# Start-up of the projection stage: the first context pieces load through ScalarE's DMA queue, and VectorE takes over one of the first high-part copies

A Trainium2 kernel in raw Bass, reviewed for correctness before it was run.

## The reference

~~~python
import numpy as np
import jax
import jax.numpy as jnp
def _softmax(x, axis=-1):
    return jax.nn.softmax(x, axis=axis)
def _gelu(x):
    return jax.nn.gelu(x, approximate=True)
def _silu(x):
    return jax.nn.silu(x)
def _sigmoid(x):
    return jax.nn.sigmoid(x)
def _layernorm(x, axis=-1, eps=1e-05):
    m = jnp.mean(x, axis=axis, keepdims=True)
    v = jnp.var(x, axis=axis, keepdims=True)
    return (x - m) / jnp.sqrt(v + eps)
def _scatter_add(tgt, idx, src, axis=0):
    return tgt.at[idx].add(src)
def _segment_sum(src, seg, n):
    return jax.ops.segment_sum(src, seg, n)
kernel_name = 'mk_xattn_ffn_d1_seqx_r2_e8336a'
def setup_inputs(seed: int=0):
    np.random.seed(seed)
    _w = jnp.asarray
    def _rec_inputs():
        import jax
        import jax.numpy as jnp
        _rk = jax.random.key(seed)
        x = 7.22e-05 + 1 * jax.random.normal(jax.random.fold_in(_rk, 1), (8, 512, 512), jnp.float32)
        _lenS = 512 - jax.random.randint(jax.random.fold_in(_rk, 7), (8,), 0, max(1, 512 // 4) + 1, jnp.int32)
        _lenS2 = 512 - jax.random.randint(jax.random.fold_in(_rk, 8), (8,), 0, max(1, 512 // 4) + 1, jnp.int32)
        _ctx_1024P = jax.random.normal(jax.random.fold_in(_rk, 11), (8, 16, 512), jnp.float32)
        _ctx_1024c = jax.random.dirichlet(jax.random.fold_in(_rk, 511), 0.3 * jnp.ones((16,), jnp.float32), (8, 512))
        _ctx_1024t = jnp.einsum('bsk,bkd->bsd', _ctx_1024c, _ctx_1024P)
        _ctx_1024t = _ctx_1024t * jax.lax.rsqrt(jnp.mean(jnp.square(_ctx_1024t)) + 1e-12) * 0.953939
        ctx_1024 = 4.13588e-05 + 0.999923 * (_ctx_1024t + 0.3 * jax.random.normal(jax.random.fold_in(_rk, 611), (8, 512, 512), jnp.float32))
        fside_1x16xSxS2_0 = 7.48737e-07 + 0.100011 * jax.random.normal(jax.random.fold_in(_rk, 13), (1, 16, 512, 512), jnp.float32)
        _validS = jnp.arange(512)[None, :] < _lenS[:, None]
        _validS2 = jnp.arange(512)[None, :] < _lenS2[:, None]
        _causal = jnp.tril(jnp.ones((512, 512), dtype=bool))
        mask_Bx1xSxS2_ik1 = jnp.where(jnp.broadcast_to(_validS2[:, None, None, :], (8, 1, 512, 512)), 1, 0).astype(jnp.int32)
        return (x, ctx_1024, fside_1x16xSxS2_0, mask_Bx1xSxS2_ik1)
    x, ctx_1024, fside_1x16xSxS2_0, mask_Bx1xSxS2_ik1 = _rec_inputs()
    def _L0_xattn_setup():
        import jax, jax.numpy as jnp
        import numpy as np
        B, S, D, H = (4, 1024, 512, 16)
        DK = D // H
        def _split_heads(x):
            b, s, _ = x.shape
            return x.reshape(b, s, H, DK).transpose(0, 2, 1, 3)
        key = jax.random.key(seed)
        ks = jax.random.split(key, 14)
        scale = 1.0 / np.sqrt(D)
        inp = {'Q': jax.random.normal(ks[0], (B, S, D), jnp.float32), 'K': jax.random.normal(ks[1], (B, S, D), jnp.float32), 'V': jax.random.normal(ks[2], (B, S, D), jnp.float32), 'mask': jax.random.randint(ks[3], (B, 1, S, S), 0, 2, jnp.int32), 'attn_bias': jax.random.normal(ks[4], (1, H, S, S), jnp.float32) * 0.1, 'Wq': jax.random.normal(ks[5], (D, D), jnp.float32) * scale, 'bq': jnp.zeros((D,), jnp.float32), 'Wk': jax.random.normal(ks[6], (D, D), jnp.float32) * scale, 'bk': jnp.zeros((D,), jnp.float32), 'Wv': jax.random.normal(ks[7], (D, D), jnp.float32) * scale, 'bv': jnp.zeros((D,), jnp.float32), 'Wo': jax.random.normal(ks[8], (D, D), jnp.float32) * scale, 'bo': jnp.zeros((D,), jnp.float32)}
        return inp
    _L0_xattn_all = _L0_xattn_setup()
    _L0_xattn_in = {k: v for k, v in _L0_xattn_all.items() if k in ('Wq', 'bq', 'Wk', 'bk', 'Wv', 'bv', 'Wo', 'bo')}
    del _L0_xattn_all
    def _L0_ffn_setup():
        import jax, jax.numpy as jnp
        import numpy as np
        TAU = 10.0
        EPS = 1e-06
        TOP_K = 8
        def _layernorm(x, g, b):
            mu = jnp.mean(x, axis=-1, keepdims=True)
            var = jnp.var(x, axis=-1, keepdims=True)
            return (x - mu) * jax.lax.rsqrt(var + 1e-05) * g + b
        def _unit_rows(W):
            n = jnp.linalg.norm(W, axis=1, keepdims=True)
            return W / jnp.maximum(n, EPS)
        key = jax.random.key(seed)
        ks = jax.random.split(key, 5)
        D, NB, H = (512, 256, 2048)
        B, S = (4, 1024)
        x = jax.random.normal(ks[0], (B, S, D), dtype=jnp.float32)
        W1 = jax.random.normal(ks[1], (H, D), dtype=jnp.float32) * (1.0 / np.sqrt(D))
        W2 = jax.random.normal(ks[2], (D, H), dtype=jnp.float32) * (1.0 / np.sqrt(H))
        ln_g = jnp.ones((D,), jnp.float32)
        ln_b = jnp.zeros((D,), jnp.float32)
        router_W = jax.random.normal(ks[3], (NB, D), dtype=jnp.float32) * 0.01
        router_b = jnp.zeros((NB,), jnp.float32)
        raw_U = jax.random.normal(ks[4], (NB, D), dtype=jnp.float32) * 0.02
        raw_V = jax.random.normal(jax.random.fold_in(key, 7), (NB, D), dtype=jnp.float32) * 0.02
        gamma = jnp.ones((1, 1, D), jnp.float32) * 0.1
        return {'x': x, 'W1': W1, 'W2': W2, 'ln_g': ln_g, 'ln_b': ln_b, 'router_W': router_W, 'router_b': router_b, 'raw_U': raw_U, 'raw_V': raw_V, 'gamma': gamma}
    _L0_ffn_all = _L0_ffn_setup()
    _L0_ffn_in = {k: v for k, v in _L0_ffn_all.items() if k in ('W1', 'W2', 'ln_g', 'ln_b', 'router_W', 'router_b', 'raw_U', 'raw_V', 'gamma')}
    del _L0_ffn_all
    return {'x': x, 'ctx_1024': ctx_1024, 'fside_1x16xSxS2_0': fside_1x16xSxS2_0, 'mask_Bx1xSxS2_ik1': mask_Bx1xSxS2_ik1, 'L0_xattn_Wq': _L0_xattn_in['Wq'], 'L0_xattn_bq': _L0_xattn_in['bq'], 'L0_xattn_Wk': _L0_xattn_in['Wk'], 'L0_xattn_bk': _L0_xattn_in['bk'], 'L0_xattn_Wv': _L0_xattn_in['Wv'], 'L0_xattn_bv': _L0_xattn_in['bv'], 'L0_xattn_Wo': _L0_xattn_in['Wo'], 'L0_xattn_bo': _L0_xattn_in['bo'], 'L0_ffn_W1': _L0_ffn_in['W1'], 'L0_ffn_W2': _L0_ffn_in['W2'], 'L0_ffn_ln_g': _L0_ffn_in['ln_g'], 'L0_ffn_ln_b': _L0_ffn_in['ln_b'], 'L0_ffn_router_W': _L0_ffn_in['router_W'], 'L0_ffn_router_b': _L0_ffn_in['router_b'], 'L0_ffn_raw_U': _L0_ffn_in['raw_U'], 'L0_ffn_raw_V': _L0_ffn_in['raw_V'], 'L0_ffn_gamma': _L0_ffn_in['gamma']}
def reference(x, ctx_1024, fside_1x16xSxS2_0, mask_Bx1xSxS2_ik1, L0_xattn_Wq, L0_xattn_bq, L0_xattn_Wk, L0_xattn_bk, L0_xattn_Wv, L0_xattn_bv, L0_xattn_Wo, L0_xattn_bo, L0_ffn_W1, L0_ffn_W2, L0_ffn_ln_g, L0_ffn_ln_b, L0_ffn_router_W, L0_ffn_router_b, L0_ffn_raw_U, L0_ffn_raw_V, L0_ffn_gamma):
    import jax
    import jax.numpy as jnp
    def _L0_xattn_ref(Q, K, V, mask, attn_bias, Wq, bq, Wk, bk, Wv, bv, Wo, bo):
        import jax, jax.numpy as jnp
        import numpy as np
        B, S, D, H = (4, 1024, 512, 16)
        DK = D // H
        def _split_heads(x):
            b, s, _ = x.shape
            return x.reshape(b, s, H, DK).transpose(0, 2, 1, 3)
        q = _split_heads(Q @ Wq.T + bq)
        k = _split_heads(K @ Wk.T + bk)
        v = _split_heads(V @ Wv.T + bv)
        scores = jnp.einsum('bhqd,bhkd->bhqk', q, k) / jnp.sqrt(jnp.float32(DK))
        scores = jnp.where(mask == 0, jnp.float32(-1000000000.0), scores)
        scores = scores + attn_bias
        probs = jax.nn.softmax(scores, axis=-1)
        out = jnp.einsum('bhqk,bhkd->bhqd', probs, v)
        out = out.transpose(0, 2, 1, 3).reshape(Q.shape[0], Q.shape[1], D)
        return out @ Wo.T + bo
    def _L0_ffn_ref(x, W1, W2, ln_g, ln_b, router_W, router_b, raw_U, raw_V, gamma):
        import jax, jax.numpy as jnp
        import numpy as np
        TAU = 10.0
        EPS = 1e-06
        TOP_K = 8
        def _layernorm(x, g, b):
            mu = jnp.mean(x, axis=-1, keepdims=True)
            var = jnp.var(x, axis=-1, keepdims=True)
            return (x - mu) * jax.lax.rsqrt(var + 1e-05) * g + b
        def _unit_rows(W):
            n = jnp.linalg.norm(W, axis=1, keepdims=True)
            return W / jnp.maximum(n, EPS)
        B, S, D = x.shape
        x_flat = x.reshape(-1, D)
        r_raw = _layernorm(x_flat, ln_g, ln_b) @ router_W.T + router_b
        r = jnp.clip(r_raw, -TAU, TAU)
        alpha = jax.nn.softplus(r)
        phi, idx = jax.lax.top_k(alpha, TOP_K)
        S_sum = jnp.sum(phi, axis=-1, keepdims=True)
        Z = phi / (S_sum + EPS) * jnp.tanh(S_sum)
        U_sel = _unit_rows(raw_U)[idx]
        V_sel = _unit_rows(raw_V)[idx]
        h_lat = jnp.einsum('nd,nkd->nk', x_flat, U_sel)
        dyn = jnp.einsum('nk,nkd->nd', h_lat * Z, V_sel).reshape(B, S, D) * gamma
        static = (jax.nn.gelu(x_flat @ W1.T, approximate=False) @ W2.T).reshape(B, S, D)
        return static + dyn
    x = x + _L0_xattn_ref(_layernorm(x, axis=-1), ctx_1024, ctx_1024, mask_Bx1xSxS2_ik1, fside_1x16xSxS2_0, L0_xattn_Wq, L0_xattn_bq, L0_xattn_Wk, L0_xattn_bk, L0_xattn_Wv, L0_xattn_bv, L0_xattn_Wo, L0_xattn_bo)
    x = x + _L0_ffn_ref(_layernorm(x, axis=-1), L0_ffn_W1, L0_ffn_W2, L0_ffn_ln_g, L0_ffn_ln_b, L0_ffn_router_W, L0_ffn_router_b, L0_ffn_raw_U, L0_ffn_raw_V, L0_ffn_gamma)
    return x
_drawn_inputs = setup_inputs
def setup_inputs(seed=0):
    import zlib
    import numpy as np
    out = dict(_drawn_inputs(seed))
    spreads = {'L0_xattn_bq': (0.0, 0.443),
     'L0_xattn_bk': (0.0, 0.8),
     'L0_xattn_bv': (0.0, 0.1),
     'L0_xattn_bo': (0.0, 0.1),
     'L0_ffn_ln_g': (1.0, 0.6),
     'L0_ffn_ln_b': (0.0, 0.8),
     'L0_ffn_router_b': (0.0, 0.8),
     'L0_ffn_gamma': (0.10000000149011612, 0.6)}
    factors = {'fside_1x16xSxS2_0': 8.0, 'L0_ffn_router_W': 8.0, 'L0_ffn_raw_U': 8.0, 'L0_ffn_raw_V': 8.0}
    for name, (base, spread) in spreads.items():
        noise = np.random.default_rng([zlib.crc32(name.encode()), seed]).standard_normal(out[name].shape)
        drawn = base * np.exp(spread * noise) if base else spread * noise
        out[name] = jnp.asarray(drawn.astype(out[name].dtype))
    for name, factor in factors.items():
        out[name] = (out[name] * factor).astype(out[name].dtype)
    return out
~~~

## The kernel before

This version passed the check below.

Parts that the change does not touch are left out, as marked.

~~~python
from contextlib import ExitStack
import concourse.bass as bass
from concourse import mybir
P = 128
F32 = mybir.dt.float32
F32R = mybir.dt.float32r
I32 = mybir.dt.int32
ALU = mybir.AluOpType
ACT = mybir.ActivationFunctionType
AX_X = mybir.AxisListType.X
PASSES = ((0, 0), (0, 1), (1, 0))
B, S, D, H = 8, 512, 512, 16
DK = D // H
NT = S // P
NC = D // P
HG = P // DK
FF = 2048
NF = FF // P
NB = 256
NL = NB // P
LN_EPS = 1e-5
UNIT_EPS = 1e-6
TAU = 10.0
MASKED = 1.0e9
QSCALE = -1.0 / float(DK) ** 0.5
def build(nc, x, ctxT, bias, mask, WqT, bq, WkT, bk, WvT, bv, WoT, bo, W1T, W2T,
          ln_g, ln_b, rWT, rb, rawU, rawV, gamma, out):
    q_d, k_d = (nc.dram_tensor(n, (NC * B, P, S), F32, kind="Internal").ap() for n in ("q_d", "k_d"))
    v_d = nc.dram_tensor("v_d", (NC * B, S, P), F32, kind="Internal").ap()
    pos_d = nc.dram_tensor("pos_d", (B, S, S), F32, kind="Internal").ap()
    att_d = nc.dram_tensor("att_d", (NC * B, P, S), F32, kind="Internal").ap()
    wo_d = nc.dram_tensor("wo_d", (2, P, NC * D), F32, kind="Internal").ap()
    wf_d = nc.dram_tensor("wf_d", (NF, P, 4, D), F32, kind="Internal").ap()
    with ExitStack() as top:
        ident = top.enter_context(nc.sbuf_tensor("ident", [P, P], F32))
        ones = top.enter_context(nc.sbuf_tensor("ones", [P, P], F32))
        neg_half = top.enter_context(nc.sbuf_tensor("neg_half", [P, NT], F32))
        ahead = Ahead(nc, top)
        with ExitStack() as early:
            late = Late(nc, early)
            project(nc, ident, ones, neg_half, x, ctxT, mask, WqT, bq, WkT, bk, WvT, bv, W1T, W2T,
                    q_d, k_d, v_d, pos_d, wf_d, bias, WoT, wo_d, ahead, late)
            kept = Kept(nc, top)
            attend(nc, ident, bias, q_d, k_d, v_d, pos_d, att_d, x, wo_d, bo, rawU, rawV, kept, ahead, late)
        blend(nc, ident, ones, neg_half, x, att_d, ln_g, ln_b, rWT, rb, gamma, wf_d, kept, ahead, out)
class Ahead:
    def __init__(self, nc, stack):
        def sb(name, shape):
            return stack.enter_context(nc.sbuf_tensor("h_" + name, shape, F32))
# ... lines 50 to 52 left out
        self.qk_in = [stack.enter_context(nc.semaphore(f"h_qk_in{n}")) for n in range(NT)]
        self.bias_in = [stack.enter_context(nc.semaphore(f"h_bias_in{n}")) for n in range(NT)]
        self.pos_in, self.q_out, self.wf_out, self.nbm_pool = (
            stack.enter_context(nc.semaphore("h_" + n)) for n in ("pos_in", "q_out", "wf_out", "nbm_pool"))
class Late:
    def __init__(self, nc, stack):
        def sb(name, shape=(P, HG, S)):
            return stack.enter_context(nc.sbuf_tensor("l_" + name, list(shape), F32, side="right"))
# ... lines 61 to 65 left out
        self.ps = stack.enter_context(nc.psum_tensor("l_ps", [P, HG, S], F32))
        self.scored, self.summed, self.exped = (
            stack.enter_context(nc.semaphore("l_" + n)) for n in ("scored", "summed", "exped"))
class Kept:
    def __init__(self, nc, stack):
        def sb(name, shape, dt=F32):
            return stack.enter_context(nc.sbuf_tensor("k_" + name, shape, dt))
# ... lines 73 to 76 left out
        self.wo_in, self.lat_in, self.bo_in, self.x_in, self.att_in, self.xb_done = (
            stack.enter_context(nc.semaphore("k_" + n))
            for n in ("wo_in", "lat_in", "bo_in", "x_in", "att_in", "xb_done"))
        self.y_out = [stack.enter_context(nc.semaphore(f"k_y_out{n}")) for n in range(2)]
def tokens(ap):
    return ap.rearrange("(t p) n -> p t n", p=P)
def need(eng, semaphore, count):
# ... lines 84 to 87 left out
def behind(g, j, lag, steps, rounds):
    if j - lag >= 0:
        return None if isinstance(g, int) and g == rounds else (g, j - lag)
    return None if isinstance(g, int) and g == 0 else (g - 1, j - lag + steps)
def walk_rounds(eng, step, last, steps, rounds):
    for g in range(rounds):
# ... lines 94 to 97 left out
def project(nc, ident, ones, neg_half, x, ctxT, mask, WqT, bq, WkT, bk, WvT, bv, W1T, W2T,
            q_d, k_d, v_d, pos_d, wf_d, bias, WoT, wo_d, ahead, late):
    NPJ = 3 * NC
    NPB = 4
    with ExitStack() as ctx:
        def sb(name, shape, dt=F32):
            return ctx.enter_context(nc.sbuf_tensor("p_" + name, shape, dt))
        def sem(name):
            return ctx.enter_context(nc.semaphore("p_" + name))
        q_s = sb("q_s", [P, NC, S])
        wf_h, wf_l = sb("wf_h", [P, 2, 2, D], F32R), sb("wf_l", [P, 2, 2, D], F32R)
        x_raw, xn, k_s = late.tiles
        c_raw, m_raw, pos = late.bias
        w_h = [sb(f"w{n}_h", [P, NC, D], F32R) for n in "qkv"]
        w_l = [sb(f"w{n}_l", [P, NC, D], F32R) for n in "qkv"]
        xT_h, xT_l = sb("xT_h", [P, NC, S], F32R), sb("xT_l", [P, NC, S], F32R)
        cT_h, cT_l = sb("cT_h", [P, NC, S], F32R), sb("cT_l", [P, NC, S], F32R)
        v_s = sb("v_s", [P, NT, D])
        pos_min = sb("pos_min", [P, NT])
# ... lines 117 to 128 left out
        ps_j = ctx.enter_context(nc.psum_tensor("p_ps_j", [P, NPB, D], F32))
# ... lines 130 to 134 left out
        w_high, w_low = sem("w_high"), sem("w_low")
        piece_in = [sem(f"piece_in{c}") for c in range(NC)]
        piece_high, piece_low = sem("piece_high"), sem("piece_low")
        pos_done, min_done, fac_done, diag_done = sem("pos_done"), sem("min_done"), sem("fac_done"), sem("diag_done")
        stats_done, mv_done, var_done, rstd_done, xn_done = (
# ... lines 140 to 149 left out
        K_AT, V_AT, Q_AT = 0, NC, NC + NT
        NVQ = NT + NC
# ... lines 152 to 157 left out
        def _(sp):
            def load_weight(n):
                _, raw, loaded, source = staging[n]
                sp.dma_start(raw, tokens(source)).then_inc(loaded, 16)
            sp.sem_inc(pos_out, 16)
            sp.sem_inc(k_out, 16)
# ... lines 164 to 166 left out
            def load_x(b):
                sp.dma_start(x_raw[:, :, :], tokens(x[b])).then_inc(x_in, 16)
            def load_c(b):
                sp.dma_start(c_raw[:, :, :], tokens(ctxT[b])).then_inc(c_in, 16)
            def load_m(b):
                sp.dma_start(m_raw[:, :, :].bitcast(I32), tokens(mask[b])).then_inc(m_in, 16)
            def store_qk(b, src, dst, out):
                sp.dma_start(dst.rearrange("(c b) p n -> b p c n", c=NC)[b], src[:, :, :]).then_inc(out, 16)
# ... lines 175 to 190 left out
            def load_ahead(part):
                if part == 0:
                    sp.wait_ge(pos_out, 16 * (NT + 1))
                    sp.wait_ge(v_out, 16 * NC * (NT + 1))
                    sp.dma_start(ahead.pos[:, :, :], tokens(pos_d[0])).then_inc(ahead.pos_in, 16)
                    sp.dma_start(ahead.bias[:, :, :], bias[0, 0:HG, 0:P, :].rearrange("h p n -> p h n")) \
                        .then_inc(ahead.bias_in[0], 16)
                    sp.wait_ge(q_out, 16 * (NT + 1))
                    sp.wait_ge(k_out, 16 * (NT + 1))
                else:
                    for n in (2 * part - 2, 2 * part - 1):
                        sp.dma_start(ahead.q[:, n, :], q_d[n]).then_inc(ahead.qk_in[n], 16)
                        sp.dma_start(ahead.k[:, n, :], k_d[n]).then_inc(ahead.qk_in[n], 16)
            def body(b, more):
# ... lines 205 to 220 left out
                store_qk(b, k_s, k_d, k_out)
                sp.wait_ge(pos_done, b + 1)
                sp.dma_start(tokens(pos_d[b]), pos[:, :, :]).then_inc(pos_out, 16)
                if more:
                    load_m(b + 1)
                else:
                    load_bias(2)
                if b == 0:
                    sp.wait_ge(wo_low, 1)
                    store_wo()
                    load_ff(b)
                sp.wait_ge(bank_free, NPB + NVQ * b + NT)
                if not more:
                    sp.wait_ge(pos_out, 16 * (B + 1))
                    load_bias(3)
                for c in range(NC):
                    sp.dma_start(tokens(v_d[B * c + b]), v_s[:, :, c * P:(c + 1) * P]).then_inc(v_out, 16)
                if more:
                    sp.wait_ge(bank_free, NPB + NVQ * (b + 1))
                    store_qk(b, q_s, q_d, q_out)
                else:
                    for c in range(NC):
                        if c == NC // 2:
                            sp.wait_ge(wf_low, b + 1)
                            store_ff(b)
                        sp.wait_ge(bank_free, NPB + NVQ * b + NT + c + 1)
                        sp.dma_start(q_d[B * c + b], q_s[:, c, :]).then_inc(q_out, 16)
                if more:
                    sp.wait_ge(wf_low, b + 1)
                    store_ff(b)
            for c in range(NC):
                sp.dma_start(xn[:, c, :], tokens(WkT)[:, c, :]).then_inc(piece_in[c], 16)
                sp.dma_start(c_raw[:, c, :], tokens(ctxT[0])[:, c, :]).then_inc(piece_in[c], 16)
                if c == 1:
                    load_x(0)
            sp.dma_start(bq_c[:, :], bq).then_inc(small_in, 16)
            sp.dma_start(bk_c[:, :], bk).then_inc(small_in, 16)
            sp.dma_start(bv_r[:, :], bv.rearrange("(a n) -> a n", a=1).broadcast_to([P, D])).then_inc(small_in, 16)
            load_weight(0)
            load_weight(1)
            sp.wait_ge(w_low, NC)
            load_m(0)
            sp.dma_start(wf[:, :, :, :].rearrange("p f i n -> p (f i) n"), tokens(WoT)).then_inc(wo_in, 16)
            walk(sp, body)
            sp.wait_ge(pos_out, 16 * (B + 1))
            sp.wait_ge(k_out, 16 * (B + 1))
            sp.wait_ge(v_out, 16 * NC * (B + 1))
        @block.gpsimd
        def _(pool):
            pool.memset(ident[:, :], 0.0).then_inc(consts_zeroed, 1)
            pool.memset(ones[:, :], 1.0).then_inc(consts_made, 1)
            pool.memset(neg_half[:, :], -0.5).then_inc(consts_made, 1)
            pool.wait_ge(consts_zeroed, 1)
            pool.affine_select(out=ident[:, :], in_=ident[:, :], compare_op=ALU.not_equal, fill=1.0, base=0,
                               pattern=[[-1, P]], channel_multiplier=1).then_inc(consts_made, 1)
            pool.wait_ge(consts_made, 3)
            def mask_tiles():
                pool.wait_ge(ahead.pos_in, 16)
                pool.wait_ge(ahead.bias_in[0], 16)
                pool.wait_ge(xn_done, NT * B)
                pool.tensor_tensor(out=late.tiles[0][:, :, :], in0=ahead.pos[:, 0:1, :].broadcast_to([P, HG, S]),
                                   in1=ahead.bias[:, :, :], op=ALU.subtract).then_inc(ahead.nbm_pool, HG)
                pool.wait_ge(ahead.bias_in[1], 16)
                pool.wait_ge(x_turned, NC * B)
                pool.tensor_tensor(out=late.tiles[1][:, :, :], in0=ahead.pos[:, 1:2, :].broadcast_to([P, HG, S]),
                                   in1=late.bias[0][:, :, :], op=ALU.subtract).then_inc(ahead.nbm_pool, HG)
            def third_mask_tiles():
                pool.wait_ge(ahead.bias_in[2], 16)
                pool.wait_ge(k_out, 16 * (B + 1))
                pool.tensor_tensor(out=late.tiles[2][:, :, :], in0=ahead.pos[:, 2:3, :].broadcast_to([P, HG, S]),
                                   in1=late.bias[1][:, :, :], op=ALU.subtract).then_inc(ahead.nbm_pool, HG)
            def root(b):
                pool.wait_ge(var_done, b + 1)
                pool.tensor_tensor(out=rstd[:, :], in0=var_e[:, :], in1=neg_half[:, :], op=ALU.pow) \
                    .then_inc(rstd_done, 1)
            def body(b, more):
                if b != 1:
                    root(b)
                if b == 0:
                    pool.wait_ge(wo_high, 1)
                    pool.tensor_tensor(out=wf_l[:, :, :, :], in0=wf[:, :, :, :], in1=wf_h[:, :, :, :].bitcast(F32),
                                       op=ALU.subtract).then_inc(wo_low, 1)
                    root(1)
                if not more:
                    mask_tiles()
                pool.wait_ge(wf_high, b + 1)
                if b == 0:
                    pool.wait_ge(wo_out, 32)
                pool.tensor_tensor(out=wf_l[:, :, :, :], in0=wf[:, :, :, :], in1=wf_h[:, :, :, :].bitcast(F32),
                                   op=ALU.subtract).then_inc(wf_low, 1)
                if not more:
                    third_mask_tiles()
            walk(pool, body)
        @block.vector
        def _(dve):
            dve.sem_inc(bank_free, NPB)
            def pieces(first, end):
                for c in range(first, end):
                    dve.wait_ge(piece_high, 2 * c + 1)
                    dve.tensor_tensor(out=w_l[1][:, c, :], in0=xn[:, c, :], in1=w_h[1][:, c, :].bitcast(F32),
                                      op=ALU.subtract).then_inc(piece_low, 1)
                    dve.wait_ge(piece_high, 2 * c + 2)
                    dve.tensor_tensor(out=cT_l[:, c, :], in0=c_raw[:, c, :], in1=cT_h[:, c, :].bitcast(F32),
                                      op=ALU.subtract).then_inc(piece_low, 1)
            def weight_low(k):
                n, raw, _, _ = staging[k]
                for c in range(NC):
                    dve.wait_ge(w_high, NC * k + c + 1)
                    dve.tensor_tensor(out=w_l[n][:, c, :], in0=raw[:, c, :], in1=w_h[n][:, c, :].bitcast(F32),
                                      op=ALU.subtract).then_inc(w_low, 1)
            def values(b, first, end):
                for t in range(first, end):
                    n = V_AT + t
                    dve.wait_ge(projected, NPJ * b + n + 1)
                    if t == 0:
                        dve.wait_ge(v_out, 16 * NC * (b + 1))
                        if b == 0:
                            dve.wait_ge(small_in, 48)
                    dve.tensor_tensor(out=v_s[:, t, :], in0=ps_j[:, n % NPB, :], in1=bv_r[:, :], op=ALU.add) \
                        .then_inc(bank_free, 1)
            def context_low(b):
                dve.wait_ge(cT_high, b)
                dve.tensor_tensor(out=cT_l[:, :, :], in0=c_raw[:, :, :], in1=cT_h[:, :, :].bitcast(F32),
                                  op=ALU.subtract).then_inc(cT_low, 1)
            def first_minima():
                for i in range(HG):
                    dve.wait_ge(late.scored, i + 1)
                    dve.wait_ge(ahead.nbm_pool, HG)
                    gate(dve, passed)
                    dve.tensor_tensor_reduce(late.tiles[0][:, i:i + 1, :], late.ps[:, i:i + 1, :],
                                             late.tiles[0][:, i:i + 1, :], 1.0, 3.0e38, ALU.add, ALU.min,
                                             late.nmax[:, 0, i:i + 1]).then_inc(late.summed, 1)
            def body(b, more):
# ... lines 354 to 375 left out
                                      op=ALU.subtract).then_inc(xT_low, 1)
                if b == 0:
                    values(b, 0, 1)
                    weight_low(1)
                    values(b, 1, 2)
                    dve.wait_ge(w_low, 2 * NC)
                dve.wait_ge(m_in, 16 * b + 16)
                dve.wait_ge(pos_out, 16 * (b + 1))
                dve.tensor_scalar(pos[:, :, :], m_raw[:, :, :].bitcast(I32), 0.0, MASKED, ALU.is_equal, ALU.mult) \
                    .then_inc(pos_done, 1)
                dve.wait_ge(pos_done, b + 1)
                dve.tensor_reduce(pos_min[:, :], pos[:, :, :], AX_X, ALU.min).then_inc(min_done, 1)
                dve.wait_ge(min_done, b + 1)
                dve.tensor_scalar(q_fac[:, :], pos_min[:, :], 0.0, None, ALU.is_equal).then_inc(fac_done, 1)
                dve.wait_ge(fac_done, b + 1)
                for t in range(NT):
                    dve.tensor_scalar(fac_diag[:, t, :], ident[:, :], q_fac[:, t:t + 1], None, ALU.mult) \
                        .then_inc(diag_done, 1)
                values(b, 0 if b else 2, NT)
                if more:
                    context_low(b + 1)
                dve.wait_ge(fac_row_done, b + 1)
                for c in range(NC):
                    n = Q_AT + c
                    dve.wait_ge(projected, NPJ * b + n + 1)
                    if c == 0:
                        dve.wait_ge(q_out, 16 * (b + 1))
                    dve.scalar_tensor_tensor(out=q_s[:, c, :], in0=ps_j[:, n % NPB, :], scalar=bq_c[:, c:c + 1],
                                             in1=fac_row[:, :], op0=ALU.add, op1=ALU.mult) \
                        .then_inc(bank_free, 1)
                    if not more and c == 0:
                        first_minima()
            pieces(0, NC // 2)
            dve.wait_ge(consts_made, 3)
            dve.tensor_copy(ones_r[:, :], ones[:, :]).then_inc(diag_done, 1)
            walk(dve, body)
        @block.scalar
        def _(act):
            def weight_high(k):
                n, raw, loaded, _ = staging[k]
                act.wait_ge(loaded, 16)
                for c in range(NC):
                    act.activation(w_h[n][:, c, :], raw[:, c, :], ACT.Copy).then_inc(w_high, 1)
            def context_high(b):
                act.wait_ge(c_in, 16 * b)
                act.activation(cT_h[:, :, :], c_raw[:, :, :], ACT.Copy).then_inc(cT_high, 1)
            def body(b, more):
                if b == 0:
                    weight_high(0)
                act.wait_ge(k_out, 16 * (b + 1))
                for c in range(NC):
                    n = K_AT + c
                    act.wait_ge(projected, NPJ * b + n + 1)
                    act.activation(k_s[:, c, :], ps_j[:, n % NPB, :], ACT.Identity, bias=bk_c[:, c:c + 1]) \
                        .then_inc(k_done, 1)
                for c in range(NC):
                    act.wait_ge(x_turned, NC * b + c + 1)
                    act.activation(xT_h[:, c, :], ps_t[:, c, :], ACT.Copy).then_inc(xT_high, 1)
                if b == 0:
                    weight_high(1)
                    act.wait_ge(wo_in, 16)
                    act.activation(wf_h[:, :, :, :], wf[:, :, :, :], ACT.Copy).then_inc(wo_high, 1)
                if more:
                    act.wait_ge(projected, NPJ * b + V_AT + NT)
                    context_high(b + 1)
                act.wait_ge(fac_turned, b + 1)
                act.activation(fac_row[:, :], ps_t[:, 0, :], ACT.Copy, scale=QSCALE).then_inc(fac_row_done, 1)
                act.wait_ge(wf_in, 64 * (b + 1))
                act.wait_ge(wf_out, 64 * (b + 1))
                act.wait_ge(wo_out, 32)
                act.activation(wf_h[:, :, :, :], wf[:, :, :, :], ACT.Copy).then_inc(wf_high, 1)
                if not more:
                    for i in range(HG):
                        act.wait_ge(late.summed, i + 1)
                        act.activation(late.tiles[0][:, i, :], late.tiles[0][:, i, :], ACT.Exp, scale=-1.0,
                                       bias=late.nmax[:, 0, i:i + 1], accum_out=late.total[:, 0, 0, i:i + 1]) \
                            .then_inc(late.exped, 1)
            for c in range(NC):
                act.wait_ge(piece_in[c], 32)
                act.activation(w_h[1][:, c, :], xn[:, c, :], ACT.Copy).then_inc(piece_high, 1)
                act.activation(cT_h[:, c, :], c_raw[:, c, :], ACT.Copy).then_inc(piece_high, 1)
            act.wait_ge(small_in, 48)
            walk(act, body)
        @block.tensor
        def _(pe):
            pe.wait_ge(consts_made, 3)
            for _ in range(8):
                pe.matmul(ps_t[:, 0, 0:P], ones[:, :], ident[:, :], start=True, stop=True)
            def factors(b):
                pe.wait_ge(diag_done, NT * (b + 1) + 1)
                pe.wait_ge(xT_low, NC * b + 1)
                pe.matmul(ps_t[:, 0, :], ones_r[:, :], fac_diag[:, :, :].rearrange("p t n -> p (t n)"),
                          start=True, stop=True).then_inc(fac_turned, 1)
            def first_keys():
                for k in range(NC):
                    for f, (m, n) in enumerate(((0, 0), (1, 0), (0, 1))):
                        if m + n == 0:
                            pe.wait_ge(piece_high, 2 * k + 2)
                        else:
                            pe.wait_ge(piece_low, 2 * k + (1 if m else 2))
                        for c in range(NC):
                            if k == 0 and f == 0:
                                pe.wait_ge(bank_free, c + 1)
                            last = pe.matmul(ps_j[:, c, :], (w_h[1], w_l[1])[m][:, k, c * P:(c + 1) * P],
                                             (cT_h, cT_l)[n][:, k, :], start=k == 0 and f == 0,
                                             stop=k == NC - 1 and f == len(PASSES) - 1)
                            if k == NC - 1 and f == len(PASSES) - 1:
                                last.then_inc(projected, 1)
            def scores(qt):
                for i in range(HG):
                    rows = slice(i * DK, (i + 1) * DK)
                    pe.matmul(late.ps[:, i, :], ahead.q[rows, 0, qt * P:(qt + 1) * P], ahead.k[rows, 0, :],
                              start=True, stop=True).then_inc(late.scored, 1)
            def body(b, more):
                def product(n, pairs):
                    if n < V_AT:
                        pe.wait_ge(bank_free, NVQ * b + n + 1)
                    elif n < Q_AT:
                        pe.wait_ge(k_done, NC * b + n - V_AT + 1)
                    else:
                        pe.wait_ge(bank_free, NPB + NVQ * b + n - Q_AT + 1)
                    for k, (w, m) in enumerate(pairs):
# ... lines 498 to 505 left out
                if b == 0:
                    first_keys()
                else:
                    for c in range(NC):
                        product(K_AT + c, features((w_h[1], w_l[1]), (cT_h, cT_l), c))
                pe.wait_ge(xn_done, NT * (b + 1))
                for c in range(NC):
# ... lines 513 to 518 left out
                for t in range(NT):
                    ts = slice(t * P, (t + 1) * P)
                    product(V_AT + t, [(a[:, k, ts], w[:, k, :]) for k in range(NC)
                                       for a, w in ((cT_h, w_h[2]), (cT_h, w_l[2]), (cT_l, w_h[2]))])
                if b > 0:
                    factors(b)
# ... lines 525 to 538 left out
def attend(nc, ident, bias, q_d, k_d, v_d, pos_d, att_d, x, wo_d, bo, rawU, rawV, kept, ahead, late):
    NG = 4
    GQ = NT
    QR = NG * GQ
    TR = QR * HG
    ROUNDS = NC * B // NG
    NN = 4
    HALF = S // 2
    BANK = (0, 1, 0, 2)
    DVE_NBM = (1, 3, 5, 7, 9, 11)
    with ExitStack() as ctx:
        def sb(name, shape, dt=F32):
            return ctx.enter_context(nc.sbuf_tensor("a_" + name, shape, dt))
        def sem(name):
            return ctx.enter_context(nc.semaphore("a_" + name))
# ... lines 554 to 565 left out
        ps_t = ctx.enter_context(nc.psum_tensor("a_ps_t", [P, 3, S], F32))
        ps_o = ctx.enter_context(nc.psum_tensor("a_ps_o", [P, HALF], F32))
# ... lines 568 to 579 left out
        def pos_rows(j, qt, end):
            return ahead.pos[:, qt:end, :] if j == 0 else pos_more[:, j - 1, qt:end, :]
        def bias_rows(i, end, qt):
            return bias_rows_of[qt][:, i:end, :]
        def wait_bias(eng, hg, qt):
            eng.wait_ge(*((ahead.bias_in[qt], 16) if hg == 0 else (bias_in[qt], 16 * hg)))
        def lagged(g, j, lag):
            return behind(g, j, lag, QR, ROUNDS)
        def half_end(g, j, lag):
            at = lagged(g, j, lag)
            return at if at and at[1] % 2 == 1 else None
        def group(at):
            return NG * at[0] + at[1] // GQ
# ... lines 593 to 600 left out
        def dve_tiles(g, j, i):
            return sum(nbm_by_dve(gg, jj, HG - 1) for gg in range(g + 1) for jj in range(QR if gg < g else j)) \
                + nbm_by_dve(g, j, i)
        def pool_tiles(g, j, i):
# ... lines 605 to 609 left out
        def _(sp):
            def load_pos(g, j):
                sp.dma_start(pos_rows(j, 0, NT), tokens(pos_d[g % (B // NG) * NG + j])).then_inc(pos_in[j], 16)
            def load_qk(g, j):
                sp.dma_start(q[:, j, :], q_d[NG * g + j]).then_inc(qk_in[j], 16)
                sp.dma_start(k[:, j, :], k_d[NG * g + j]).then_inc(qk_in[j], 16)
            def load_v(g, j):
                sp.dma_start(v[:, j, :, :], tokens(v_d[NG * g + j])).then_inc(v_in[j], 16)
            def store(n, j):
                sp.wait_ge(y_done, 2 * n + 2)
                sp.dma_start(att_d[n], y[:, j % 2, :]).then_inc(y_out[j % 2], 16)
            def before(g, j):
                return (g, j - 1) if j else (g - 1, NG - 1)
            sp.sem_inc(y_out[0], 16)
            sp.sem_inc(y_out[1], 16)
# ... lines 625 to 641 left out
            for n in range(2):
                sp.dma_start(kept.wo[n][:, :, :].rearrange("p c n -> p (c n)").bitcast(F32), wo_d[n]).then_inc(kept.wo_in, 16)
            sp.dma_start(kept.x1[:, 0, :, :], tokens(x[0])).then_inc(kept.x_in, 16)
            sp.dma_start(kept.x1[:, 1, 0:NL, :], tokens(rawU)).then_inc(kept.lat_in, 16)
            sp.dma_start(kept.x1[:, 1, NL:2 * NL, :], tokens(rawV)).then_inc(kept.lat_in, 16)
            sp.dma_start(kept.bo_r[:, :], bo.rearrange("(a n) -> a n", a=1).broadcast_to([P, D])).then_inc(kept.bo_in, 16)
            round_of(0, True)
# ... lines 649 to 659 left out
        def _(pool):
# ... lines 661 to 664 left out
            def step(hg, g, j, half):
# ... lines 666 to 670 left out
                n = HG - nbm_by_dve(g, j, HG - 1)
                for first, end in ((0, n),) if g or j >= GQ else ((i, i + 1) for i in range(n)):
                    pool.wait_ge(turned, tiles((g, j)) + end)
                    pool.tensor_tensor(out=t_s[j % NN][:, first:end, :],
# ... lines 675 to 692 left out
        def _(pe):
            pe.sem_inc(turned, NN * HG)
            def step(g, j, more):
                if more:
# ... lines 697 to 703 left out
                    if at := half_end(g, j, 3):
                        pe.wait_ge(rows_kept, half(at) + 1)
                    for i in range(HG if g or j > 1 else 0):
                        rows = slice(i * DK, (i + 1) * DK)
                        pe.matmul(ps_s[:, i, :], q[rows, b, qt * P:(qt + 1) * P], k[rows, b, :],
                                  start=True, stop=True).then_inc(scored, 1)
                def turn(at, i):
                    if i == 0:
                        need(pe, kept_act, 2 * quad(at))
                    elif i == 2:
                        pe.wait_ge(kept_act, 2 * quad(at) + 1)
                    else:
                        need(pe, kept_dve, 2 * quad(at) - 2 + (i + 1) // 2)
                    pe.wait_ge(exped, tiles(at) + i + 1)
# ... lines 718 to 734 left out
                def spread(at):
                    pe.wait_ge(cols_spread, half(at) + 1)
                    pe.wait_ge(summed, tiles((g, j)) + 1 if more else TR * ROUNDS)
                    for n in range(2):
                        last = pe.transpose(ps_s[:, 0, n * P:(n + 1) * P],
# ... lines 740 to 766 left out
        def _(dve):
# ... lines 768 to 776 left out
            def row_min(g, j, i):
                dve.wait_ge(scored, tiles((g, j)) + i + 1)
                if nbm_by_dve(g, j, i):
                    dve.wait_ge(nbm_dve, dve_tiles(g, j, i))
                    added = pos_rows(j // GQ, j % GQ, j % GQ + 1)
                else:
                    dve.wait_ge(nbm_pool, pool_tiles(g, j, i))
                    added = t_s[j % NN][:, i:i + 1, :]
# ... lines 785 to 816 left out
        def _(act):
            def keep(at, i):
                act.wait_ge(turned, HG * NN + tiles(at) + i + 1)
                half_free(act, at)
                dst, src = keep_tile(at, i)
                act.activation(dst, src, ACT.Copy).then_inc(kept_act, 1)
            def step(g, j, more):
                at = lagged(g, j, 1)
                if ended := half_end(g, j, 2):
# ... lines 826 to 828 left out
                    act.activation(r_cols[:, p, :, :, :], rinv[:, p, :, :, :].broadcast_to([P, 2, HG, DK]),
                                   ACT.Copy).then_inc(cols_spread, 1)
                if at:
                    keep(at, 0)
                for i in range(HG):
# ... lines 834 to 842 left out
                    if i == 0 and ended:
                        act.wait_ge(rows_turned, half(ended) + 1)
                        need(act, y_done, half(ended) - 1)
                        act.activation(r_rows[:, ended[1] // 2 % 2, :], ps_s[:, 0, 0:HALF], ACT.Copy) \
                            .then_inc(rows_kept, 1)
            walk(act, step, 2)
def blend(nc, ident, ones, neg_half, x, att_d, ln_g, ln_b, rWT, rb, gamma, wf_d, kept, ahead, out):
    LAG = 2
    NG = 4
    NW = 4
    TURNS = NC + NL
    with ExitStack() as ctx:
        def sb(name, shape, dt=F32):
            return ctx.enter_context(nc.sbuf_tensor("n_" + name, shape, dt))
        def sem(name):
            return ctx.enter_context(nc.semaphore("n_" + name))
# ... lines 859 to 886 left out
        ps_m = ctx.enter_context(nc.psum_tensor("n_ps_m", [P, 2, S], F32))
        ps_h = ctx.enter_context(nc.psum_tensor("n_ps_h", [P, 2, S], F32))
        ps_y = ctx.enter_context(nc.psum_tensor("n_ps_y", [P, NT, D], F32))
# ... lines 890 to 916 left out
        ADD_AT = 5
        O_AT = (6, 7)
        Z_AT = 9
        R_AT = (10, 11, 12)
        FIRST_R = 2
        def h_step(b):
            return 7 if b == 0 else 1
        def att_halves(m):
            return [a[:, 1, :, :] for a in zT] if m == 0 else [a[:, :, :] for a in aT]
        def z_bank(m, c):
            return ps_y[:, c, :] if m == 0 else ps_m[:, c % 2, :]
        def walk(eng, body):
            for b in range(B):
                body(b, b % 2, b < B - 1)
        def block_before(b, f, lag):
            if f >= lag:
                return b, f - lag
            return None if isinstance(b, int) and b == 0 else (b - 1, f - lag + NF)
        block = ctx.enter_context(nc.Block())
        @block.sync
        def _(sp):
# ... lines 938 to 946 left out
            def load_x(b, p):
                sp.dma_start(x1[:, p, :, :], tokens(x[b])).then_inc(x_in, 16)
            def store(b, p):
                sp.wait_ge(y_done, NT * (b + 1))
                sp.dma_start(tokens(out[b]), x1[:, p, :, :]).then_inc(y_out, 16)
            sp.dma_start(rw_f, tokens(rWT)).then_inc(w_in, 16)
            for dst, v, n in ((gam_r, gamma, D), (r_row[:, :], rb, NB)):
                sp.dma_start(dst, row(v, n)).then_inc(rows_in, 16)
# ... lines 955 to 1025 left out
        def _(dve):
# ... lines 1027 to 1036 left out
            def residual(m, p, tiles):
                for t in tiles:
                    dve.wait_ge(xb_done, NT * m + t + 1)
                    dve.wait_ge(o_ready, NT * m + t + 1)
                    mixed = ps_y[:, t, :] if m == 0 else ps_m[:, t % 2, :]
                    dve.tensor_tensor(out=x1[:, p, t, :], in0=mixed, in1=x1[:, p, t, :], op=ALU.add) \
                        .then_inc(o_read, 1)
# ... lines 1044 to 1229 left out
        def _(act):
            def high(n, src, dst):
                act.wait_ge(turned, n)
                act.activation(dst, src, ACT.Copy).then_inc(t_high, 1)
            def z_highs(m, p):
                for c in range(NC):
# ... lines 1236 to 1243 left out
            def att_high(m):
# ... lines 1245 to 1247 left out
                for c in range(NC):
                    act.activation(att_halves(m)[0][:, c, :], az[:, c, :], ACT.Copy).then_inc(a_high, 1)
            def keep_lat(m, t):
                act.wait_ge(r_read, NT * m + t + 1)
                act.activation(hl[:, t, :], ps_m[:, t % 2, NB:2 * NB], ACT.Copy).then_inc(hl_read, 1)
            def soften(m):
                act.wait_ge(clip_done, m + 1)
# ... lines 1255 to 1305 left out
        def _(pe):
# ... lines 1307 to 1315 left out
            def project_out(m, t):
# ... lines 1317 to 1320 left out
                for k in range(NC):
                    if t == 0:
                        pe.wait_ge(a_low, NC * m + k + 1)
                    last = sums(ps_y[:, t, :] if m == 0 else ps_m[:, t % 2, :],
                                [a[:, k:k + 1, :] for a in att_halves(m)], [w_[:, k:k + 1, :] for w_ in wo], t, 1,
                                k == 0, k == NC - 1)
# ... lines 1327 to 1449 left out
INPUTS = ("x", "ctxT", "bias", "mask", "WqT", "bq", "WkT", "bk", "WvT", "bv", "WoT", "bo", "W1T", "W2T",
          "ln_g", "ln_b", "rWT", "rb", "rawU", "rawV", "gamma")
def kernel(x, ctx_1024, fside_1x16xSxS2_0, mask_Bx1xSxS2_ik1, L0_xattn_Wq, L0_xattn_bq, L0_xattn_Wk, L0_xattn_bk,
# ... lines 1453 to 1457 left out
    given = {
        "x": x, "ctxT": np.asarray(ctx_1024).transpose(0, 2, 1), "bias": fside_1x16xSxS2_0,
        "mask": np.asarray(mask_Bx1xSxS2_ik1)[:, 0],
        "WqT": np.asarray(L0_xattn_Wq).T, "bq": np.asarray(L0_xattn_bq).reshape(NC, P).T, "WkT": np.asarray(L0_xattn_Wk).T, "bk": np.asarray(L0_xattn_bk).reshape(NC, P).T,
# ... lines 1462 to 1469 left out
    for name in INPUTS:
        a = np.ascontiguousarray(given[name])
        arrays["in_" + name] = a
        aps.append(nc.dram_tensor("in_" + name, a.shape, mybir.dt.from_np(a.dtype), kind="ExternalInput").ap())
    out = nc.dram_tensor("out_x", (B, S, D), F32, kind="ExternalOutput").ap()
# ... lines 1475 to 1478 left out
~~~

## The change

The change shortens the lead-in before the first key matmul. ScalarE issues the first two `c_raw` pieces on its own DMA queue while SP issues the `WkT` pieces, so the two operands of a piece no longer queue behind one issuer. VectorE, idle at that point, makes the high part `cT_h[:, 0, :]` while ScalarE makes `w_h[1][:, 0, :]`. The total of eight `piece_high` increments is kept, and VectorE's first wait is raised to 2 so that it covers both copies.

~~~diff
--- before.py
+++ after.py
@@ -249,9 +249,10 @@
                     sp.wait_ge(wf_low, b + 1)
                     store_ff(b)
             for c in range(NC):
                 sp.dma_start(xn[:, c, :], tokens(WkT)[:, c, :]).then_inc(piece_in[c], 16)
-                sp.dma_start(c_raw[:, c, :], tokens(ctxT[0])[:, c, :]).then_inc(piece_in[c], 16)
+                if c > 1:
+                    sp.dma_start(c_raw[:, c, :], tokens(ctxT[0])[:, c, :]).then_inc(piece_in[c], 16)
                 if c == 1:
                     load_x(0)
             sp.dma_start(bq_c[:, :], bq).then_inc(small_in, 16)
             sp.dma_start(bk_c[:, :], bk).then_inc(small_in, 16)
@@ -315,9 +316,9 @@
         def _(dve):
             dve.sem_inc(bank_free, NPB)
             def pieces(first, end):
                 for c in range(first, end):
-                    dve.wait_ge(piece_high, 2 * c + 1)
+                    dve.wait_ge(piece_high, 2 * c + 1 if c else 2)
                     dve.tensor_tensor(out=w_l[1][:, c, :], in0=xn[:, c, :], in1=w_h[1][:, c, :].bitcast(F32),
                                       op=ALU.subtract).then_inc(piece_low, 1)
                     dve.wait_ge(piece_high, 2 * c + 2)
                     dve.tensor_tensor(out=cT_l[:, c, :], in0=c_raw[:, c, :], in1=cT_h[:, c, :].bitcast(F32),
@@ -404,8 +405,10 @@
                                              in1=fac_row[:, :], op0=ALU.add, op1=ALU.mult) \
                         .then_inc(bank_free, 1)
                     if not more and c == 0:
                         first_minima()
+            dve.wait_ge(piece_in[0], 32)
+            dve.tensor_copy(cT_h[:, 0, :], c_raw[:, 0, :]).then_inc(piece_high, 1)
             pieces(0, NC // 2)
             dve.wait_ge(consts_made, 3)
             dve.tensor_copy(ones_r[:, :], ones[:, :]).then_inc(diag_done, 1)
             walk(dve, body)
@@ -449,12 +452,15 @@
                         act.wait_ge(late.summed, i + 1)
                         act.activation(late.tiles[0][:, i, :], late.tiles[0][:, i, :], ACT.Exp, scale=-1.0,
                                        bias=late.nmax[:, 0, i:i + 1], accum_out=late.total[:, 0, 0, i:i + 1]) \
                             .then_inc(late.exped, 1)
+            for c in range(2):
+                act.dma_start(c_raw[:, c, :], tokens(ctxT[0])[:, c, :]).then_inc(piece_in[c], 16)
             for c in range(NC):
                 act.wait_ge(piece_in[c], 32)
                 act.activation(w_h[1][:, c, :], xn[:, c, :], ACT.Copy).then_inc(piece_high, 1)
-                act.activation(cT_h[:, c, :], c_raw[:, c, :], ACT.Copy).then_inc(piece_high, 1)
+                if c > 0:
+                    act.activation(cT_h[:, c, :], c_raw[:, c, :], ACT.Copy).then_inc(piece_high, 1)
             act.wait_ge(small_in, 48)
             walk(act, body)
         @block.tensor
         def _(pe):
~~~

## The check

The check is the build for the chip, then a run in the instruction-level simulator with its race detector on. The run must end, and the outputs must be finite and agree with the reference within bounds. The ways it can end:

A. it passes
B. a data race: two accesses to the same memory (SBUF, PSUM or DRAM) that nothing orders, a PSUM bank conflict among them
C. a semaphore race: a wait that different increments can meet, or an increment or clear that is not ordered with a wait and can change what the wait sees
D. deadlock or hang: instructions wait on each other for ever, whether the build finds the cycle, the simulator stops, or the run times out
E. NaN or inf turns up in an output or on the way
F. wrong values: finite, but they differ from the reference by more than the check allows
G. a read of memory that was never written or still holds another tile's data, or an access out of bounds
H. the build refuses the kernel: no space, an operand or instruction that the hardware rules do not allow, or a check of the builder such as low-precision accumulation
I. the chip stops the program with an error

## The review, before the run

**`piece_high`, now with two producers (least trusted).** Before, all eight increments came from ScalarE in program order, so a count named exactly which copies had ended. Now VectorE gives one, d1, from `dve.tensor_copy(cT_h[:, 0, :], c_raw[:, 0, :]).then_inc(piece_high, 1)`. ScalarE gives seven: a1 = `w_h` piece 0, a2 = `w_h` piece 1, a3 = `cT_h` piece 1, a4 = `w_h` piece 2, and so on.

Take PE's first wait in `first_keys`, `pe.wait_ge(piece_high, 2 * k + 2)` with k = 0, so count 2. The intended set is {a1, d1}. ScalarE skips its `cT_h` copy at c = 0, so after a1 it waits only for `piece_in[1]` and issues a2. Nothing orders a2 behind d1. `piece_in[1]` is fed by the `xn` and `c_raw` loads of piece 1, and neither depends on VectorE.

So {a1, a2} also meets the wait. PE would then stream `cT_h[:, 0, :]` with no order against VectorE's write. By count alone the wait of 4 for k = 1 could likewise be met by {a1, a2, a3, a4}, and 6 by a1 to a6, but PE's `piece_low` waits before them rest on VectorE increments issued after d1, so d1 is already known there. Only 8 needs every increment.

VectorE has the same ambiguity at `2 * c + 1 if c else 2`. Its `w_h` piece 0 is safe, since any two increments include a1. The following `cT_l` subtraction reads `cT_h[:, 0, :]`, which the same engine has just written. The Trainium skill, in "VectorE: DVE Perf Modes", says that a read after a write on that engine needs a semaphore, and count 2 does not prove d1. The waits of 3 and 4 do include a2 and a3 respectively, so piece 1 is covered.

**Likely timing.** From the skill's rates, a ScalarE copy of 512 columns takes about 613 ns, and an fp32 VectorE copy should be shorter. Both start on `piece_in[0] >= 32`. d1 should land before a1 and well before a2. The simulated values should therefore be right, and only a detector that judges a wait by its possible increments objects.

**`piece_in[0]` and `piece_in[1]`.** Each gets 16 from SP's `xn` load and 16 from ScalarE's `c_raw` load. Every wait asks for 32, the whole total, so only both DMAs together can meet it. Safe, also with VectorE as a second waiter. Pieces 2 and 3 keep both loads on SP.

**Counts and deadlock.** `piece_high` totals 1 + 7 = 8, and the largest wait is 8. `piece_low` still totals 8. VectorE's new wait depends only on DMAs, and ScalarE issues its two DMAs before its first wait. No cycle.

**Buffers.** `c_raw` pieces 0 and 1 are written once before their readers, in their first use. The two queues write disjoint slices. The refill of `c_raw` and the rewrite of `cT_h` by `context_high(1)` come after this first use; the latter waits for `projected`. Safe apart from the missing edge above.

**PSUM.** The change adds no PSUM access. `first_keys` still waits for `bank_free`.

**Operands and build.** `tensor_copy` from F32 into F32R is already used for `ones_r`. Shapes are [128, 512] on both sides. A plain load from ScalarE is an ordinary HWDGE DMA. No allocation grows.

**Numerics.** `cT_l` is the residual against whatever high part was written, so moving the rounding to VectorE keeps the split consistent.

**Uninitialised reads.** Only an early PE read of `cT_h[:, 0, :]` could see unwritten bytes in the run, and the timing makes that unlikely.

The raised first wait shows that count 1 was seen to be ambiguous. It does not stop ScalarE from reaching 2 alone. The fault is in the semaphore itself, so a semaphore report is likelier than a data-race report on `cT_h`.

A 0.16, B 0.17, C 0.61, D 0.01, E 0.01, F 0.01, G 0.01, H 0.01, I 0.01

Forecast: C

## The result

The version failed with a semaphore race.

~~~text
SemaphoreRace: Activation (I-895) increments semaphore 129:p_piece_high from 2 to 3 and is not ordered after DVE (I-366)'s wait for it >= 2, which can be met by DVE (I-364) (incremented it to 1) and also by this update: on hardware the wait may pass after either.
~~~

## The repair

A later version passed the same check. Against the failing version:

~~~diff
--- before.py
+++ after.py
@@ -128,18 +128,19 @@
         ps_t = late.ps
         ps_j = ctx.enter_context(nc.psum_tensor("p_ps_j", [P, NPB, D], F32))
         consts_made = sem("consts_made")
         consts_zeroed = sem("consts_zeroed")
         small_in = sem("small_in")
         x_in, c_in, m_in = sem("x_in"), sem("c_in"), sem("m_in")
         vw_in, qw_in = sem("vw_in"), sem("qw_in")
         w_high, w_low = sem("w_high"), sem("w_low")
         piece_in = [sem(f"piece_in{c}") for c in range(NC)]
+        first_high = sem("first_high")
         piece_high, piece_low = sem("piece_high"), sem("piece_low")
         pos_done, min_done, fac_done, diag_done = sem("pos_done"), sem("min_done"), sem("fac_done"), sem("diag_done")
         stats_done, mv_done, var_done, rstd_done, xn_done = (
             sem("stats_done"), sem("mv_done"), sem("var_done"), sem("rstd_done"), sem("xn_done"))
         x_turned, xT_high, xT_low = sem("x_turned"), sem("xT_high"), sem("xT_low")
         cT_high, cT_low = sem("cT_high"), sem("cT_low")
         fac_turned, fac_row_done = sem("fac_turned"), sem("fac_row_done")
         wf_in, wf_high, wf_low, wf_out = sem("wf_in"), sem("wf_high"), sem("wf_low"), ahead.wf_out
         wo_in, wo_high, wo_low, wo_out = sem("wo_in"), sem("wo_high"), sem("wo_low"), sem("wo_out")
@@ -311,22 +312,22 @@
                                    op=ALU.subtract).then_inc(wf_low, 1)
                 if not more:
                     third_mask_tiles()
             walk(pool, body)
         @block.vector
         def _(dve):
             dve.sem_inc(bank_free, NPB)
             def pieces(first, end):
                 for c in range(first, end):
-                    dve.wait_ge(piece_high, 2 * c + 1 if c else 2)
+                    dve.wait_ge(piece_high, max(2 * c, 1))
                     dve.tensor_tensor(out=w_l[1][:, c, :], in0=xn[:, c, :], in1=w_h[1][:, c, :].bitcast(F32),
                                       op=ALU.subtract).then_inc(piece_low, 1)
-                    dve.wait_ge(piece_high, 2 * c + 2)
+                    dve.wait_ge(*((piece_high, 2 * c + 1) if c else (first_high, 1)))
                     dve.tensor_tensor(out=cT_l[:, c, :], in0=c_raw[:, c, :], in1=cT_h[:, c, :].bitcast(F32),
                                       op=ALU.subtract).then_inc(piece_low, 1)
             def weight_low(k):
                 n, raw, _, _ = staging[k]
                 for c in range(NC):
                     dve.wait_ge(w_high, NC * k + c + 1)
                     dve.tensor_tensor(out=w_l[n][:, c, :], in0=raw[:, c, :], in1=w_h[n][:, c, :].bitcast(F32),
                                       op=ALU.subtract).then_inc(w_low, 1)
             def values(b, first, end):
@@ -401,19 +402,19 @@
                     dve.wait_ge(projected, NPJ * b + n + 1)
                     if c == 0:
                         dve.wait_ge(q_out, 16 * (b + 1))
                     dve.scalar_tensor_tensor(out=q_s[:, c, :], in0=ps_j[:, n % NPB, :], scalar=bq_c[:, c:c + 1],
                                              in1=fac_row[:, :], op0=ALU.add, op1=ALU.mult) \
                         .then_inc(bank_free, 1)
                     if not more and c == 0:
                         first_minima()
             dve.wait_ge(piece_in[0], 32)
-            dve.tensor_copy(cT_h[:, 0, :], c_raw[:, 0, :]).then_inc(piece_high, 1)
+            dve.tensor_copy(cT_h[:, 0, :], c_raw[:, 0, :]).then_inc(first_high, 1)
             pieces(0, NC // 2)
             dve.wait_ge(consts_made, 3)
             dve.tensor_copy(ones_r[:, :], ones[:, :]).then_inc(diag_done, 1)
             walk(dve, body)
         @block.scalar
         def _(act):
             def weight_high(k):
                 n, raw, loaded, _ = staging[k]
                 act.wait_ge(loaded, 16)
@@ -470,19 +471,21 @@
             def factors(b):
                 pe.wait_ge(diag_done, NT * (b + 1) + 1)
                 pe.wait_ge(xT_low, NC * b + 1)
                 pe.matmul(ps_t[:, 0, :], ones_r[:, :], fac_diag[:, :, :].rearrange("p t n -> p (t n)"),
                           start=True, stop=True).then_inc(fac_turned, 1)
             def first_keys():
                 for k in range(NC):
                     for f, (m, n) in enumerate(((0, 0), (1, 0), (0, 1))):
                         if m + n == 0:
-                            pe.wait_ge(piece_high, 2 * k + 2)
+                            pe.wait_ge(piece_high, 2 * k + 1)
+                            if k == 0:
+                                pe.wait_ge(first_high, 1)
                         else:
                             pe.wait_ge(piece_low, 2 * k + (1 if m else 2))
                         for c in range(NC):
                             if k == 0 and f == 0:
                                 pe.wait_ge(bank_free, c + 1)
                             last = pe.matmul(ps_j[:, c, :], (w_h[1], w_l[1])[m][:, k, c * P:(c + 1) * P],
                                              (cT_h, cT_l)[n][:, k, :], start=k == 0 and f == 0,
                                              stop=k == NC - 1 and f == len(PASSES) - 1)
                             if k == NC - 1 and f == len(PASSES) - 1:
~~~

## Which parts matter

Each of these was run through the same check:

- only the part of the repair at lines 137 to 137 (from `piece_high, piece_low = sem("piece_high"), sem("piece_low")`) of the failing version: failed with a semaphore race, as before
- the repair without its part at lines 320 to 323 (from `dve.wait_ge(piece_high, 2 * c + 1 if c else 2)`) of the failing version: failed with a data race ("RaceCondition: Single-core race (core 0) / READ(p_cT_h) without proper synchronization with prior op WRITE(p_cT_h) which is DVE instruction #1, but this READ is only synchronized with DVE instructions through #0. / Prior Instruction I-364 : DVE TensorCopy wait:S[p_piece_in0]>=32 out=[dt.float32r@p_cT_h_set:[[2048, 128], [1, 512]]] in=[dt.float32@l_bias1_set:[[2048, 128], [1, 512]]]  update:S[p_first_high]++1")
- the repair without its part at lines 410 to 410 (from `dve.tensor_copy(cT_h[:, 0, :], c_raw[:, 0, :]).then_inc(piece_high, 1)`) of the failing version: failed with a semaphore race ("SemaphoreRace: DVE (I-366) waits for semaphore $130 p_piece_high >= 1, which can be met by DVE (I-364) (incremented it to 1) and also by Activation (I-893) (incremented it to 2): on hardware the wait may pass after either.")
- the repair without its part at lines 479 to 479 (from `pe.wait_ge(piece_high, 2 * k + 2)`) of the failing version: failed with a data race ("RaceCondition: Single-core race (core 0) / READ(p_cT_h) without proper synchronization with prior op WRITE(p_cT_h) which is DVE instruction #1, but this READ is only synchronized with DVE instructions through #0. / Prior Instruction I-364 : DVE TensorCopy wait:S[p_piece_in0]>=32 out=[dt.float32r@p_cT_h_set:[[2048, 128], [1, 512]]] in=[dt.float32@l_bias1_set:[[2048, 128], [1, 512]]]  update:S[p_first_high]++1")

## Why

**The fault.** `piece_high` had one producer before the change and has two after it, while the waits still read its value as naming particular copies. VectorE adds one increment, d1:

`dve.tensor_copy(cT_h[:, 0, :], c_raw[:, 0, :]).then_inc(piece_high, 1)`

ScalarE adds seven. It skips `cT_h` piece 0 under `if c > 0:`, so its first three are a1 (`w_h` piece 0), a2 (`w_h` piece 1) and a3 (`cT_h` piece 1). Between a1 and a2 it waits only for `piece_in[1]`, which two DMAs feed. Nothing orders a2 behind d1 or behind VectorE's wait.

**The message.** The tool has I-364 taking the count to 1. A part run prints I-364 as a VectorE TensorCopy that writes `p_cT_h`, so it is d1. Every other increment is ScalarE's, in program order, so a1 makes 2 and a2 makes 3. I-895, "from 2 to 3", is therefore a2.

I-366 waits for at least 2. In the run without the change at line 410, I-366 waits for at least 1, and the only printed VectorE wait for 1 on `piece_high` there is the first one in `pieces`. So I-366 belongs to `2 * c + 1 if c else 2` at c = 0, provided the numbering is the same in both versions.

That wait is met by {d1, a1} or by {a1, a2}. The second set says nothing of d1. PE's `pe.wait_ge(piece_high, 2 * k + 2)` at k = 0 has the same two sets; the tool stopped at the VectorE wait.

**The repair.** d1 moves to its own semaphore, `first_high`, where a count of 1 can mean only d1. `piece_high` is ScalarE's alone again, with seven increments, and each count names a prefix: 1 is `w_h` piece 0, 2 is `w_h` piece 1, 3 is `cT_h` piece 1, and so on to 7. VectorE's `max(2 * c, 1)` and `2 * c + 1`, and PE's `2 * k + 1`, follow that list. Both readers of `cT_h` piece 0 wait on `first_high`.

The part runs decide what counts:

- The new semaphore's declaration alone changes nothing.
- With d1 left on `piece_high`, the ambiguity stays, now at the wait for 1, between I-364 and I-893.
- Without the new VectorE waits there is a data race on `p_cT_h` against I-364. The reader is not printed. PE waits on `first_high` there, so it should be VectorE's own `cT_l` subtraction at c = 0.
- Without the new PE waits the same data race appears. VectorE waits on `first_high` there, so the reader should be PE's first matmul pass.

The repair is thus a cure and not only a quieter checker: it supplies two ordering edges that the detector demands. No hunk of it is idle. The DMAs moved to ScalarE's queue stay as they were, so they are not the cause.

**Not settled.** The renumbered counts and the added `first_high` waits share hunks and were not run apart. By arithmetic, PE's old wait for 8 could not be met by seven increments; that alone as a hang was not run. VectorE's use of pieces 2 and 3 lies in lines left out.

## On a chip

Harm is possible but unlikely at the usual timing: if a2 landed before d1, PE could read `cT_h[:, 0, :]` before it was written and give wrong keys for the first batch without an error. By the Trainium skill's ScalarE and VectorE rates d1 should land well before a2, but nothing in the code enforces it. The skill's page "VectorE: DVE Perf Modes" also reports stale same-engine reads without a semaphore. It adds that one intervening VectorE operation removed them in its measurements, and here the `w_l` subtraction of piece 0 lies between d1 and VectorE's own `cT_l` subtraction, so a stale read there is less likely; no run on a chip is shown.

## The review in hindsight

The forecast C was right. The deciding step was listing the increments by producer and finding that "{a1, a2} also meets the wait", after checking that ScalarE needs only `piece_in[1]` before a2.

The review led with PE's wait, while the tool named VectorE's. It had covered that wait with "VectorE has the same ambiguity at `2 * c + 1 if c else 2`", and was right that `w_h` piece 0 is safe as data there: the tool objects to the wait, whatever that instruction reads.

Its point that VectorE's read of its own `cT_h` piece 0 needs a proven d1 is supported by the run without the new VectorE waits, which reports a data race against I-364 whose reader is inferred to be that subtraction. Its argument for C over B also held, since in the failing version the tool reported the shared semaphore.

## What to carry to other kernels

When a step moves from one engine to another but keeps incrementing the same semaphore, list for every wait all sets of increments that can reach its count. If an engine can reach the count without the other's increment, the count proves nothing about the moved step, and raising the wait does not help while the new count can still be reached without that increment. Give the moved step its own semaphore, renumber the waits on the old one, and make every reader wait on the new one, including the engine that wrote the data.
